# DLRM tower: redistribution of the left-factor and X0-transpose evacuations between PSUM banks ps6 and ps7 and between ScalarE and VectorE

A Trainium2 kernel in raw Bass, reviewed for correctness before it was run.

## The reference

~~~python
import numpy as np
import jax
import jax.numpy as jnp
def _softmax(x, axis=-1):
    return jax.nn.softmax(x, axis=axis)
def _gelu(x):
    return jax.nn.gelu(x, approximate=True)
def _silu(x):
    return jax.nn.silu(x)
def _sigmoid(x):
    return jax.nn.sigmoid(x)
def _layernorm(x, axis=-1, eps=1e-05):
    m = jnp.mean(x, axis=axis, keepdims=True)
    v = jnp.var(x, axis=axis, keepdims=True)
    return (x - m) / jnp.sqrt(v + eps)
def _scatter_add(tgt, idx, src, axis=0):
    return tgt.at[idx].add(src)
def _segment_sum(src, seg, n):
    return jax.ops.segment_sum(src, seg, n)
kernel_name = 'mk_dlrm_tower_d1_rec_r8_7ca2cd'
def setup_inputs(seed: int=0):
    np.random.seed(seed)
    _w = jnp.asarray
    def _rec_inputs():
        import jax
        import jax.numpy as jnp
        _tk = jax.random.key(seed)
        dense_ctx = jax.random.normal(jax.random.fold_in(_tk, 190), (512, 16), jnp.float32)
        ids = jnp.stack([jax.random.randint(jax.random.fold_in(_tk, 200 + f), (512,), 0, v, jnp.int32) for f, v in enumerate([1000, 1000, 1000, 1000, 125000, 1250, 1000, 1000, 1250, 1250, 1000, 12500, 12500, 125000, 1000, 1000, 12500, 12500, 1000, 1000, 125000, 12500, 1250, 125000])], axis=1)
        tbl_0 = 0.05 * jax.random.normal(jax.random.fold_in(_tk, 500 + 0), (1000, 16), jnp.float32)
        tbl_1 = 0.05 * jax.random.normal(jax.random.fold_in(_tk, 500 + 1), (1000, 16), jnp.float32)
        tbl_2 = 0.05 * jax.random.normal(jax.random.fold_in(_tk, 500 + 2), (1000, 16), jnp.float32)
        tbl_3 = 0.05 * jax.random.normal(jax.random.fold_in(_tk, 500 + 3), (1000, 16), jnp.float32)
        tbl_4 = 0.05 * jax.random.normal(jax.random.fold_in(_tk, 500 + 4), (125000, 16), jnp.float32)
        tbl_5 = 0.05 * jax.random.normal(jax.random.fold_in(_tk, 500 + 5), (1250, 16), jnp.float32)
        tbl_6 = 0.05 * jax.random.normal(jax.random.fold_in(_tk, 500 + 6), (1000, 16), jnp.float32)
        tbl_7 = 0.05 * jax.random.normal(jax.random.fold_in(_tk, 500 + 7), (1000, 16), jnp.float32)
        tbl_8 = 0.05 * jax.random.normal(jax.random.fold_in(_tk, 500 + 8), (1250, 16), jnp.float32)
        tbl_9 = 0.05 * jax.random.normal(jax.random.fold_in(_tk, 500 + 9), (1250, 16), jnp.float32)
        tbl_10 = 0.05 * jax.random.normal(jax.random.fold_in(_tk, 500 + 10), (1000, 16), jnp.float32)
        tbl_11 = 0.05 * jax.random.normal(jax.random.fold_in(_tk, 500 + 11), (12500, 16), jnp.float32)
        tbl_12 = 0.05 * jax.random.normal(jax.random.fold_in(_tk, 500 + 12), (12500, 16), jnp.float32)
        tbl_13 = 0.05 * jax.random.normal(jax.random.fold_in(_tk, 500 + 13), (125000, 16), jnp.float32)
        tbl_14 = 0.05 * jax.random.normal(jax.random.fold_in(_tk, 500 + 14), (1000, 16), jnp.float32)
        tbl_15 = 0.05 * jax.random.normal(jax.random.fold_in(_tk, 500 + 15), (1000, 16), jnp.float32)
        tbl_16 = 0.05 * jax.random.normal(jax.random.fold_in(_tk, 500 + 16), (12500, 16), jnp.float32)
        tbl_17 = 0.05 * jax.random.normal(jax.random.fold_in(_tk, 500 + 17), (12500, 16), jnp.float32)
        tbl_18 = 0.05 * jax.random.normal(jax.random.fold_in(_tk, 500 + 18), (1000, 16), jnp.float32)
        tbl_19 = 0.05 * jax.random.normal(jax.random.fold_in(_tk, 500 + 19), (1000, 16), jnp.float32)
        tbl_20 = 0.05 * jax.random.normal(jax.random.fold_in(_tk, 500 + 20), (125000, 16), jnp.float32)
        tbl_21 = 0.05 * jax.random.normal(jax.random.fold_in(_tk, 500 + 21), (12500, 16), jnp.float32)
        tbl_22 = 0.05 * jax.random.normal(jax.random.fold_in(_tk, 500 + 22), (1250, 16), jnp.float32)
        tbl_23 = 0.05 * jax.random.normal(jax.random.fold_in(_tk, 500 + 23), (125000, 16), jnp.float32)
        _rk = jax.random.fold_in(_tk, 7)
        W_top1 = 0.0693375 * jax.random.normal(jax.random.fold_in(_tk, 801), (208, 512), jnp.float32)
        W_top2 = 0.0441942 * jax.random.normal(jax.random.fold_in(_tk, 802), (512, 256), jnp.float32)
        W_top3 = 0.0625 * jax.random.normal(jax.random.fold_in(_tk, 803), (256, 1), jnp.float32)
        b_top1 = jnp.zeros((512,), jnp.float32)
        b_top2 = jnp.zeros((256,), jnp.float32)
        return (dense_ctx, ids, tbl_0, tbl_1, tbl_2, tbl_3, tbl_4, tbl_5, tbl_6, tbl_7, tbl_8, tbl_9, tbl_10, tbl_11, tbl_12, tbl_13, tbl_14, tbl_15, tbl_16, tbl_17, tbl_18, tbl_19, tbl_20, tbl_21, tbl_22, tbl_23, W_top1, b_top1, W_top2, b_top2, W_top3)
    dense_ctx, ids, tbl_0, tbl_1, tbl_2, tbl_3, tbl_4, tbl_5, tbl_6, tbl_7, tbl_8, tbl_9, tbl_10, tbl_11, tbl_12, tbl_13, tbl_14, tbl_15, tbl_16, tbl_17, tbl_18, tbl_19, tbl_20, tbl_21, tbl_22, tbl_23, W_top1, b_top1, W_top2, b_top2, W_top3 = _rec_inputs()
    def _L0_rec_setup():
        import jax, jax.numpy as jnp
        import numpy as np
        B, F, D = (512, 24, 16)
        LAYER_SIZES = [64, 64, 64]
        def _cin_forward(X0, Ws):
            F_ = X0.shape[1]
            Xk = X0
            outs = []
            for W in Ws:
                H_prev = Xk.shape[1]
                Wr = W.reshape(F_, H_prev, W.shape[1])
                Xk = jnp.einsum('bfd,bhd,fho->bod', X0, Xk, Wr)
                outs.append(Xk.sum(axis=2))
            return jnp.concatenate(outs, axis=1)
        key = jax.random.key(seed)
        k0, k1, k2, k3 = jax.random.split(key, 4)
        X0 = jax.random.normal(k0, (B, F, D), dtype=jnp.float32)
        prev = F
        Ws = []
        for k, h in zip((k1, k2, k3), LAYER_SIZES):
            Ws.append(jax.random.normal(k, (prev * F, h), dtype=jnp.float32) * 0.01)
            prev = h
        return {'X0': X0, 'W0': Ws[0], 'W1': Ws[1], 'W2': Ws[2]}
    _L0_rec_all = _L0_rec_setup()
    _L0_rec_in = {k: v for k, v in _L0_rec_all.items() if k in ('W0', 'W1', 'W2')}
    del _L0_rec_all
    return {'dense_ctx': dense_ctx, 'ids': ids, 'tbl_0': tbl_0, 'tbl_1': tbl_1, 'tbl_2': tbl_2, 'tbl_3': tbl_3, 'tbl_4': tbl_4, 'tbl_5': tbl_5, 'tbl_6': tbl_6, 'tbl_7': tbl_7, 'tbl_8': tbl_8, 'tbl_9': tbl_9, 'tbl_10': tbl_10, 'tbl_11': tbl_11, 'tbl_12': tbl_12, 'tbl_13': tbl_13, 'tbl_14': tbl_14, 'tbl_15': tbl_15, 'tbl_16': tbl_16, 'tbl_17': tbl_17, 'tbl_18': tbl_18, 'tbl_19': tbl_19, 'tbl_20': tbl_20, 'tbl_21': tbl_21, 'tbl_22': tbl_22, 'tbl_23': tbl_23, 'W_top1': W_top1, 'b_top1': b_top1, 'W_top2': W_top2, 'b_top2': b_top2, 'W_top3': W_top3, 'L0_rec_W0': _L0_rec_in['W0'], 'L0_rec_W1': _L0_rec_in['W1'], 'L0_rec_W2': _L0_rec_in['W2']}
def reference(dense_ctx, ids, tbl_0, tbl_1, tbl_2, tbl_3, tbl_4, tbl_5, tbl_6, tbl_7, tbl_8, tbl_9, tbl_10, tbl_11, tbl_12, tbl_13, tbl_14, tbl_15, tbl_16, tbl_17, tbl_18, tbl_19, tbl_20, tbl_21, tbl_22, tbl_23, W_top1, b_top1, W_top2, b_top2, W_top3, L0_rec_W0, L0_rec_W1, L0_rec_W2):
    import jax
    import jax.numpy as jnp
    def _L0_rec_ref(X0, W0, W1, W2):
        import jax, jax.numpy as jnp
        import numpy as np
        B, F, D = (512, 24, 16)
        LAYER_SIZES = [64, 64, 64]
        def _cin_forward(X0, Ws):
            F_ = X0.shape[1]
            Xk = X0
            outs = []
            for W in Ws:
                H_prev = Xk.shape[1]
                Wr = W.reshape(F_, H_prev, W.shape[1])
                Xk = jnp.einsum('bfd,bhd,fho->bod', X0, Xk, Wr)
                outs.append(Xk.sum(axis=2))
            return jnp.concatenate(outs, axis=1)
        return _cin_forward(X0, (W0, W1, W2))
    e = jnp.stack([tbl_0[ids[:, 0]], tbl_1[ids[:, 1]], tbl_2[ids[:, 2]], tbl_3[ids[:, 3]], tbl_4[ids[:, 4]], tbl_5[ids[:, 5]], tbl_6[ids[:, 6]], tbl_7[ids[:, 7]], tbl_8[ids[:, 8]], tbl_9[ids[:, 9]], tbl_10[ids[:, 10]], tbl_11[ids[:, 11]], tbl_12[ids[:, 12]], tbl_13[ids[:, 13]], tbl_14[ids[:, 14]], tbl_15[ids[:, 15]], tbl_16[ids[:, 16]], tbl_17[ids[:, 17]], tbl_18[ids[:, 18]], tbl_19[ids[:, 19]], tbl_20[ids[:, 20]], tbl_21[ids[:, 21]], tbl_22[ids[:, 22]], tbl_23[ids[:, 23]]], axis=1)
    z = _L0_rec_ref(e, L0_rec_W0, L0_rec_W1, L0_rec_W2)
    z = z.reshape(z.shape[0], -1)
    h = jnp.concatenate([z, dense_ctx], axis=1)
    h = jnp.maximum(h @ W_top1 + b_top1, 0.0)
    h = jnp.maximum(h @ W_top2 + b_top2, 0.0)
    y = h @ W_top3
    return y
_drawn_inputs = setup_inputs
def setup_inputs(seed=0):
    import zlib
    import numpy as np
    out = dict(_drawn_inputs(seed))
    spreads = {'b_top1': (0.0, 0.1), 'b_top2': (0.0, 0.1)}
    factors = {'tbl_0': 8.0,
     'tbl_1': 8.0,
     'tbl_2': 8.0,
     'tbl_3': 8.0,
     'tbl_4': 8.0,
     'tbl_5': 8.0,
     'tbl_6': 8.0,
     'tbl_7': 8.0,
     'tbl_8': 8.0,
     'tbl_9': 8.0,
     'tbl_10': 8.0,
     'tbl_11': 8.0,
     'tbl_12': 8.0,
     'tbl_13': 8.0,
     'tbl_14': 8.0,
     'tbl_15': 8.0,
     'tbl_16': 8.0,
     'tbl_17': 8.0,
     'tbl_18': 8.0,
     'tbl_19': 8.0,
     'tbl_20': 8.0,
     'tbl_21': 8.0,
     'tbl_22': 8.0,
     'tbl_23': 8.0,
     'L0_rec_W0': 8.0,
     'L0_rec_W1': 8.0,
     'L0_rec_W2': 8.0}
    for name, (base, spread) in spreads.items():
        noise = np.random.default_rng([zlib.crc32(name.encode()), seed]).standard_normal(out[name].shape)
        drawn = base * np.exp(spread * noise) if base else spread * noise
        out[name] = jnp.asarray(drawn.astype(out[name].dtype))
    for name, factor in factors.items():
        out[name] = (out[name] * factor).astype(out[name].dtype)
    return out
~~~

## The kernel before

This version passed the check below.

~~~python
from contextlib import ExitStack
import numpy as np
import concourse.bass as bass
from concourse import mybir
B, F, D = 512, 24, 16
H = 64
PARTS = 3
XR = PARTS * F
TILES = B // 128
PAIRS = 2 * TILES
HB = 32
N = HB * D
LAST = TILES - 1
KD = F // 2 + 1
KC = 5
C1 = -(-KD // KC)
U2 = 8
V2 = 16
I2, J2 = F // U2, H // V2
GB = 8
GP = HB // GB
FH = F // 2
GC = (FH + 1) * GB
M1, M2 = 512, 256
Q1, Q2 = M1 // 128, M2 // 128
HEAD = 20
def dlrm_tower(nc, ids, tables, dense_t, w0a, w0b, w1, w2, wt1, bt1, wt2, bt2, wt3,
               sel_a1, sel_b1, sel_x0, sel_n, eye_f, eye_b, mask, x1_rows, out):
    f32, bf16, i32 = mybir.dt.float32, mybir.dt.bfloat16, mybir.dt.int32
    ALU, ACT, AX = mybir.AluOpType, mybir.ActivationFunctionType, mybir.AxisListType
    L1_OPS, OPS = 3, 3 + 2 * I2
    SLOTS = [(0, 1), (2, 3), (0, 1), (2,), (3,), (0,), (1,), (2,), (3,)]
    def ops(p, idx):
        if isinstance(p, int) and p == -1:
            return idx + 1
        n = p * OPS + (idx + L1_OPS + 1)
        return n - L1_OPS if isinstance(p, int) and p == PAIRS - 1 else n
    def slot_free(p, idx):
        first, last = isinstance(p, int) and p <= 0, isinstance(p, int) and p == PAIRS - 1
        if idx in (0, 1):
            if first:
                return None if p == -1 else ops(-1, 2)
            return ops(p - 1, (6, 8)[idx])
        if idx == 2:
            return ops(p, 0)
        if idx in (3, 4):
            return ops(p - 1, 8) if last else ops(p, 1)
        if idx in (5, 6):
            return ops(p - 1, 6) if last else ops(p, 2)
        return ops(p, idx - 4)
    AUX6 = ["T1", "X0n_e", "X2T_e", "G1_e", "X0n_o", "X2T_o", "G1_o"]
    AUX7 = ["T0", "A1_e0", "A1_e1", "G0_e", "A1_o0", "A1_o1", "G0_o"]
    PRE6, PRE7 = 3, 3
    def aux6(t, name):
        order = [x for x in AUX6 if x[0] != "T"] if isinstance(t, int) else AUX6
        return t * len(AUX6) + (PRE6 + order.index(name) + 1)
    def aux7(t, name):
        order = [x for x in AUX7 if x[0] == "G"] if isinstance(t, int) else AUX7
        return t * len(AUX7) + (PRE7 + order.index(name) + 1)
    with ExitStack() as ctx:
        def sb(name, shape, dt=f32):
            return ctx.enter_context(nc.sbuf_tensor(name, shape, dt))
        def psum(name, shape):
            return ctx.enter_context(nc.psum_tensor(name, shape, f32))
        def sem(name):
            return ctx.enter_context(nc.semaphore(name))
        ids_sb = sb("ids_sb", [128, TILES, F], i32)
        w0a_sb = sb("w0a_sb", [128, C1, H])
        w0b_sb = sb("w0b_sb", [128, C1, H])
        w0_sb = sb("w0_sb", [128, C1, H])
        w1_sb = sb("w1_sb", [128, I2, J2, H])
        w2_sb = sb("w2_sb", [128, FH, H])
        wt1a_sb = sb("wt1a_sb", [128, M1])
        wt1b_sb = sb("wt1b_sb", [H + D, M1])
        wt2_sb = sb("wt2_sb", [128, Q1, M2])
        wt3_sb = sb("wt3_sb", [128, Q2])
        bt1_sb = sb("bt1_sb", [128, Q1])
        bt2_sb = sb("bt2_sb", [128, Q2])
        sel_a1_sb = sb("sel_a1_sb", [XR, 128], bf16)
        sel_b1_sb = sb("sel_b1_sb", [XR, C1, 128], bf16)
        sel_x0_sb = sb("sel_x0_sb", [XR, I2, 128], bf16)
        sel_n_sb = sb("sel_n_sb", [XR, F], bf16)
        eye_f_sb = sb("eye_f_sb", [128, 128])
        eye_b_sb = sb("eye_b_sb", [128, 128], bf16)
        mask_sb = sb("mask_sb", [128, GB])
        emb = sb("emb", [128, TILES, F, D])
        rest = sb("rest", [128, D, F])
        parts = sb("parts", [128, D, PARTS, F], bf16)
        x0t = sb("x0t", [XR, PAIRS * 2 * N], bf16)
        a1 = sb("a1", [128, 2, 2, N])
        z1a = sb("z1a", [128, 2, 2, N])
        z1b = sb("z1b", [128, 2, N])
        x1_sb = sb("x1_sb", [128, N])
        bx = sb("bx", [128, 2, 2, J2, N])
        z2 = sb("z2", [128, I2, 2, J2, N])
        x2_sb = sb("x2_sb", [128, N])
        x2t = sb("x2t", [128, GP, 128])
        bd = sb("bd", [128, 2 * GP, 2, FH + 1, GB])
        g_sb = sb("g_sb", [128, 2, FH + 1, PAIRS, HB])
        s1 = sb("s1", [128, PAIRS, HB])
        in_a = sb("in_a", [128, PAIRS, 2, HB])
        in_b = sb("in_b", [H + D, PAIRS, 2, HB])
        h1 = z2[:, 0, 0]
        h2 = z2[:, 0, 1, 0:Q2]
        y_sb = sb("y_sb", [1, B])
        ring = psum("ring", [128, 4, N])
        x1_ps = psum("x1_ps", [128, N])
        x2_ps = psum("x2_ps", [128, N])
        ps6 = psum("ps6", [128, N])
        ps7 = psum("ps7", [128, N])
        ids_in = sem("ids_in")
        consts_in = sem("consts_in")
        w0_in = sem("w0_in")
        w_in = sem("w_in")
        head_landed = sem("head_landed")
        landed = [sem("landed_%d" % t) for t in range(TILES)]
        split_step = sem("split_step")
        parts_ready = sem("parts_ready")
        w0_ready = sem("w0_ready")
        reps_ready = sem("reps_ready")
        z_ready = sem("z_ready")
        x1_done = sem("x1_done")
        l2_done = sem("l2_done")
        s1_ready = sem("s1_ready")
        b_copied = sem("b_copied")
        x1_stored = sem("x1_stored_0"), sem("x1_stored_1")
        b_ready = sem("b_ready_0"), sem("b_ready_1")
        aux6_full, aux6_free = sem("aux6_full"), sem("aux6_free")
        aux7_full, aux7_free = sem("aux7_full"), sem("aux7_free")
        x0t_ready = sem("x0t_ready")
        a1_ready = sem("a1_ready")
        bd_ready = sem("bd_ready")
        sum_cols = sem("sum_cols")
        x2_copied = sem("x2_copied")
        x2t_ready = sem("x2t_ready")
        g_ready = sem("g_ready")
        z3_done = sem("z3_done")
        in_ready_v = sem("in_ready_v")
        z3_ready_v, z3_ready_a = sem("z3_ready_v"), sem("z3_ready_a")
        h1_done = sem("h1_done")
        h1_ready_v, h1_ready_a = sem("h1_ready_v"), sem("h1_ready_a")
        h2_done = sem("h2_done")
        h2_ready_v, h2_ready_a = sem("h2_ready_v"), sem("h2_ready_a")
        y_done, y_ready, y_out = sem("y_done"), sem("y_ready"), sem("y_out")
        block = ctx.enter_context(nc.Block())
        def split(builder, engine, t, first, end, turn, final):
            e = emb[:, t, first:end].rearrange("p f d -> p d f")
            left = rest[:, :, first:end]
            hi, mid, lo = (parts[:, :, k, first:end] for k in range(PARTS))
            builder.tensor_copy(hi, e).then_inc(split_step, 1)
            engine.wait_ge(split_step, 3 * turn + 1)
            builder.tensor_tensor(left, e, hi, ALU.subtract).then_inc(split_step, 1)
            engine.wait_ge(split_step, 3 * turn + 2)
            builder.tensor_copy(mid, left).then_inc(split_step, 1)
            engine.wait_ge(split_step, 3 * turn + 3)
            step = builder.tensor_tensor(lo, left, mid, ALU.subtract)
            if final:
                step.then_inc(parts_ready, 1)
        def x0t_pieces(t, part, bank):
            at = x0t[:, t * 4 * N:(t + 1) * 4 * N] if isinstance(t, int) else x0t[:, bass.ds(t * (4 * N), 4 * N)]
            dst = at.rearrange("r (q d b) -> r q d b", q=4, b=HB)[:, :, 8 * part:8 * part + 8]
            src = bank[:].bitcast(bf16)[0:XR, :].rearrange("r (d q b) -> r q d b", q=4, b=HB)
            return [(dst[:, q], src[:, q]) for q in range(4)]
        @block.sync
        def _(sp):
            sp.dma_start(ids_sb[:], ids).then_inc(ids_in, 16)
            for dst, src in ((eye_b_sb, eye_b), (sel_a1_sb, sel_a1), (sel_b1_sb, sel_b1), (sel_x0_sb, sel_x0)):
                sp.dma_start(dst[:], src).then_inc(consts_in, 16)
            for dst, src in ((w0a_sb, w0a), (w0b_sb, w0b)):
                sp.dma_start(dst[:], src).then_inc(w0_in, 16)
            for dst, src in ((w1_sb[:], w1), (sel_n_sb[:], sel_n), (mask_sb[:], mask), (eye_f_sb[:], eye_f),
                             (w2_sb[:], w2),
                             (wt1a_sb[:], wt1[0:128]), (wt1b_sb[:], wt1[128:2 * H + H + D]),
                             (wt2_sb[:], wt2), (wt3_sb[:], wt3), (bt1_sb[:], bt1), (bt2_sb[:], bt2),
                             (in_b[H:H + D].rearrange("p a s b -> p (a s b)"), dense_t)):
                sp.dma_start(dst, src).then_inc(w_in, 16)
            for p in range(PAIRS):
                if p:
                    sp.wait_ge(b_ready[0], 16 * p)
                    sp.wait_ge(b_ready[1], 16 * p)
                if p >= 2:
                    sp.wait_ge(z_ready, ops(p - 2, OPS - 1))
                sp.wait_ge(b_copied, p + 1)
                for s in range(2):
                    sp.dma_start(x1_rows[p, s].rearrange("v j n -> j v n"), x1_sb[s * H:(s + 1) * H])\
                        .then_inc(x1_stored[s], 16)
                for s in range(2):
                    sp.wait_ge(x1_stored[s], 16 * (p + 1))
                    src = x1_rows[p, s:s + 1].rearrange("a v j n -> a v (j n)").to_broadcast([U2, V2, J2 * N])
                    sp.dma_start(bx[:, p % 2, s], src).then_inc(b_ready[s], 16)
            sp.wait_ge(y_ready, 1)
            sp.dma_start(out, y_sb[:]).then_inc(y_out, 16)
            sp.wait_ge(y_out, 16)
        @block.gpsimd
        def _(pool):
            pool.wait_ge(ids_in, 16)
            for t in range(TILES):
                for f in range(F):
                    nc.gpsimd.indirect_dma_start(
                        out=emb[:, t, f, :], out_offset=None, in_=tables[f][:, :],
                        in_offset=bass.IndirectOffsetOnAxis(ap=ids_sb[:, t, f:f + 1], axis=0),
                    ).then_inc(head_landed if t == 0 and f < HEAD else landed[t], 16)
                if t:
                    pool.wait_ge(landed[t], 16 * F)
                    pool.wait_ge(x0t_ready, 2 * t)
                    split(nc.gpsimd, pool, t, 0, F, t + 1, True)
        @block.vector
        def _(dve):
            def layer1(p, idx, q):
                if idx == 0:
                    if not (isinstance(p, int) and p == -1):
                        dve.wait_ge(x1_done, p + 1)
                    dve.wait_ge(a1_ready, p * 2 + 4)
                dve.wait_ge(reps_ready, ops(p, idx))
                b = SLOTS[idx][0]
                if idx < 2:
                    left = a1[:, q, idx].rearrange("p (a n) -> p a n", a=1).to_broadcast([128, 2, N])
                    nc.vector.tensor_tensor(z1a[:, idx], ring[:, b:b + 2], left, ALU.mult).then_inc(z_ready, 1)
                else:
                    nc.vector.tensor_tensor(z1b[:], ring[:, b:b + 2], a1[:, q], ALU.mult).then_inc(z_ready, 1)
            def layer2(p, i, s, q):
                if i == 0:
                    dve.wait_ge(b_ready[s], p * 16 + 16)
                if s == 0 and not (isinstance(p, int) and p == 0):
                    dve.wait_ge(l2_done, p * I2 + (i + 1 - I2))
                idx = L1_OPS + 2 * i + s
                dve.wait_ge(reps_ready, ops(p, idx))
                b = SLOTS[idx][0]
                x0 = ring[:, b:b + 1].to_broadcast([128, J2, N])
                nc.vector.tensor_tensor(z2[:, i, s], x0, bx[:, q, s], ALU.mult).then_inc(z_ready, 1)
            def sum_x1(p):
                dve.wait_ge(b_copied, p + 1)
                at = s1[:, p] if isinstance(p, int) else s1[:, bass.ds(p, 1)].rearrange("p a b -> p (a b)")
                nc.vector.reduce_sum(at, x1_ps[:].rearrange("p (d b) -> p b d", b=HB), AX.X).then_inc(s1_ready, 1)
            def period(p, q, last=False):
                if not last:
                    for idx in range(L1_OPS):
                        layer1(p, idx, 1 - q)
                for i in range(I2):
                    for s in range(2):
                        layer2(p, i, s, q)
                    if i == 1 and not last:
                        sum_x1(p + 1)
            def x0t_copy(t, count):
                dve.wait_ge(aux6_full, count)
                for dst, src in x0t_pieces(t, 1, ps6):
                    cp = nc.vector.tensor_copy(dst, src)
                cp.then_inc(aux6_free, 1)
                dve.wait_ge(aux6_free, count)
                dve.sem_inc(x0t_ready, 1)
            dve.wait_ge(w_in, 16 * 12)
            nc.vector.tensor_copy(bd[:, :, :, FH, :].rearrange("p q c b -> p (q c) b"),
                                  mask_sb[:].rearrange("p (a b) -> p a b", a=1).to_broadcast([128, 4 * GP, GB]))\
                .then_inc(sum_cols, 1)
            dve.wait_ge(w0_in, 32)
            nc.vector.tensor_tensor(w0_sb[:], w0a_sb[:], w0b_sb[:], ALU.add).then_inc(w0_ready, 1)
            dve.wait_ge(head_landed, 16 * HEAD)
            split(nc.vector, dve, 0, 0, HEAD, 0, False)
            dve.wait_ge(landed[0], 16 * (F - HEAD))
            split(nc.vector, dve, 0, HEAD, F, 1, True)
            x0t_copy(0, 1)
            def a1_copy(q):
                dve.wait_ge(aux6_full, 2 + q)
                nc.vector.tensor_copy(a1[:, q, 1], ps6[:]).then_inc(aux6_free, 1)
                dve.wait_ge(aux6_free, 2 + q)
                dve.sem_inc(a1_ready, 1)
            a1_copy(0)
            for idx in range(L1_OPS):
                layer1(-1, idx, 0)
            a1_copy(1)
            sum_x1(0)
            period(0, 0)
            with dve.Fori(0, LAST) as t:
                x0t_copy(t + 1, aux6(t, "T1"))
                period(t * 2 + 1, 1)
                period(t * 2 + 2, 0)
            period(PAIRS - 1, 1, last=True)
            for s in range(2):
                nc.vector.tensor_copy(in_a[0:H, :, s, :], s1[s * H:(s + 1) * H])
            for first, end in ((0, PAIRS - 1), (PAIRS - 1, PAIRS)):
                dve.wait_ge(g_ready, 2 * end)
                for s in range(2):
                    cp = nc.vector.tensor_copy(in_a[H:2 * H, first:end, s, :], g_sb[H:2 * H, s, FH, first:end])
                cp.then_inc(in_ready_v, 1)
            dve.wait_ge(z3_done, 1)
            nc.vector.tensor_copy(in_b[0:H, :, 1, :],
                                  x2_ps[H:2 * H, 0:PAIRS * HB].rearrange("p (a b) -> p a b", b=HB))\
                .then_inc(z3_ready_v, 1)
            for q in range(1, Q1, 2):
                dve.wait_ge(h1_done, q + 1)
                nc.vector.tensor_scalar(h1[:, q], ring[:, q], bt1_sb[:, q:q + 1], 0.0,
                                        ALU.add, ALU.max).then_inc(h1_ready_v, 1)
            dve.wait_ge(h2_done, 2)
            nc.vector.tensor_scalar(h2[:, 1], x2_ps[:], bt2_sb[:, 1:2], 0.0, ALU.add, ALU.max)\
                .then_inc(h2_ready_v, 1)
            dve.wait_ge(y_done, 1)
            nc.vector.tensor_copy(y_sb[:], ps6[0:1, :]).then_inc(y_ready, 1)
        @block.tensor
        def _(pe):
            def cols(p, s):
                return x0t[:, p * (2 * N) + s * N:p * (2 * N) + (s + 1) * N] if isinstance(p, int) else \
                    x0t[:, bass.ds(p * (2 * N) + s * N, N)]
            def select(dst, sel, p, s):
                return nc.tensor.matmul(dst, sel, cols(p, s), start=True, stop=True)
            def reps(p, idx):
                free = slot_free(p, idx)
                if free is not None:
                    pe.wait_ge(z_ready, free)
                if idx < 2:
                    todo = [(sel_b1_sb[:, c], idx) for c in range(2)]
                elif idx == 2:
                    todo = [(sel_b1_sb[:, 2], s) for s in range(2)]
                else:
                    i, s = divmod(idx - L1_OPS, 2)
                    todo = [(sel_x0_sb[:, i], s)]
                for b, (sel, s) in zip(SLOTS[idx], todo):
                    mm = select(ring[:, b], sel, p + 1 if idx < L1_OPS else p, s)
                mm.then_inc(reps_ready, 1)
            def halves(acc, w, z, first, final):
                for s in range(2):
                    mm = nc.tensor.matmul(acc[s * H:(s + 1) * H, :], w, z(s), start=first, stop=final)
                return mm
            def main1(p, c):
                if c == 0:
                    pe.wait_ge(z_ready, ops(p, 1))
                    if not (isinstance(p, int) and p == -1):
                        pe.wait_ge(s1_ready, p + 1)
                if c == 2:
                    pe.wait_ge(z_ready, ops(p, 2))
                mm = halves(x1_ps, w0_sb[:, c], lambda s: z1b[:, s] if c == 2 else z1a[:, s, c], c == 0, c == 2)
                if c == 2:
                    mm.then_inc(x1_done, 1)
            def main2(p, i, j):
                if j == 0:
                    pe.wait_ge(z_ready, ops(p, L1_OPS + 2 * i + 1))
                    if i == 0 and not (isinstance(p, int) and p == 0):
                        pe.wait_ge(x2_copied, p * 1)
                mm = halves(x2_ps, w1_sb[:, i, j], lambda s: z2[:, i, s, j],
                            (i, j) == (0, 0), (i, j) == (I2 - 1, J2 - 1))
                if j == J2 - 1:
                    mm.then_inc(l2_done, 1)
            def transposes(tiles, part, count):
                bank, free = ((ps7, aux7_free), (ps6, aux6_free))[part]
                pe.wait_ge(parts_ready, tiles)
                if not (isinstance(count, int) and count == 1):
                    pe.wait_ge(free, count - 1)
                for d in range(8):
                    tp = nc.tensor.transpose(bank[:].bitcast(bf16)[0:XR, d * 128:(d + 1) * 128],
                                             parts[:, 8 * part + d].rearrange("p a f -> p (a f)"), eye_b_sb[:])
                tp.then_inc((aux7_full, aux6_full)[part], 1)
            def left_factor(p, s, count, parts_in, bank=7):
                bank, full, free = (ps7, aux7_full, aux7_free) if bank == 7 else (ps6, aux6_full, aux6_free)
                pe.wait_ge(x0t_ready, parts_in)
                pe.wait_ge(free, count - 1)
                select(bank[:], sel_a1_sb[:], p, s).then_inc(full, 1)
            def x0_by_column(p, count):
                pe.wait_ge(aux6_free, count - 1)
                for s in range(2):
                    for g in range(GP):
                        by_group = x0t[:].rearrange("r (m g) -> r g m", g=GP)[:, g]
                        at = p * (2 * 128) + s * 128
                        c = by_group[:, at:at + 128] if isinstance(p, int) else by_group[:, bass.ds(at, 128)]
                        q = s * GP + g
                        mm = nc.tensor.matmul(ps6[:, q * F:(q + 1) * F], c, sel_n_sb[:], start=True, stop=True)
                mm.then_inc(aux6_full, 1)
            def x2_by_column(p, count):
                pe.wait_ge(x2_copied, p + 1)
                pe.wait_ge(aux6_free, count - 1)
                for g in range(GP):
                    c = x2_sb[:].rearrange("r (m g) -> r g m", g=GP)[:, g]
                    tp = nc.tensor.transpose(ps6[:, g * 128:(g + 1) * 128], c, eye_f_sb[:])
                tp.then_inc(aux6_full, 1)
            def outer_sums(p, count6, count7):
                pe.wait_ge(x2t_ready, p + 1)
                pe.wait_ge(bd_ready, p + 1)
                for g in range(GP):
                    if g == 0:
                        pe.wait_ge(aux7_free, count7 - 1)
                    if g == 2:
                        pe.wait_ge(aux6_free, count6 - 1)
                    bank = (ps7, ps6)[g // 2]
                    for s in range(2):
                        at = (g % 2 * 2 + s) * GC
                        for c in range(2):
                            mm = nc.tensor.matmul(bank[c * H:(c + 1) * H, at:at + GC], x2t[:, g, s * H:(s + 1) * H],
                                                  bd[:, s * GP + g, c].rearrange("p k b -> p (k b)"),
                                                  start=True, stop=True)
                    if g == 1:
                        mm.then_inc(aux7_full, 1)
                    if g == 3:
                        mm.then_inc(aux6_full, 1)
            def early(p, t, x, last=False):
                if not last:
                    reps(p, 1)
                main2(p - 1, 1, 2)
                if not last:
                    reps(p, 2)
                main2(p - 1, 1, 3)
                reps(p, 3)
                reps(p, 4)
                if not last:
                    main1(p, 0)
                reps(p, 5)
                reps(p, 6)
                if not last:
                    main1(p, 1)
                main2(p - 1, 2, 0)
                main2(p - 1, 2, 1)
                reps(p, 7)
                main2(p - 1, 2, 2)
                main2(p - 1, 2, 3)
                reps(p, 8)
                if not last:
                    main1(p, 2)
                x2_by_column(p - 1, aux6(t, "X2T_" + x))
                main2(p, 0, 0)
                outer_sums(p - 1, aux6(t, "G1_" + x), aux7(t, "G0_" + x))
            def late(p, t, x, last=False):
                main2(p, 0, 1)
                main2(p, 0, 2)
                if x == "e" and not last:
                    transposes(t + 2, 0, aux7(t, "T0"))
                    transposes(t + 2, 1, aux6(t, "T1"))
                main2(p, 0, 3)
                if x == "e" and not last:
                    main2(p, 1, 0)
                if not last:
                    left_factor(p + 2, 0, aux7(t, "A1_%s0" % x), t * 2 + 4)
                    reps(p + 1, 0)
                main2(p, 1, 1 if x == "e" and not last else 0)
                if not last:
                    left_factor(p + 2, 1, aux7(t, "A1_%s1" % x), t * 2 + 4)
                x0_by_column(p, aux6(t, "X0n_" + x))
                if x == "o" or last:
                    main2(p, 1, 1)
            def mlp_in_a(q, first=0):
                end = PAIRS if first else PAIRS - 1
                nc.tensor.matmul(ring[:, q, first * 2 * HB:end * 2 * HB], wt1a_sb[:, q * 128:(q + 1) * 128],
                                 in_a[:, first:end].rearrange("p a s b -> p (a s b)"), start=(first == 0), stop=False)
            pe.wait_ge(consts_in, 16 * 4)
            transposes(1, 0, 1)
            transposes(1, 1, 1)
            left_factor(0, 0, 2, 2)
            left_factor(0, 1, 2, 2, bank=6)
            for idx in range(L1_OPS):
                reps(-1, idx)
            pe.wait_ge(w0_ready, 1)
            for c in range(C1):
                main1(-1, c)
            left_factor(1, 0, 3, 2)
            left_factor(1, 1, 3, 2, bank=6)
            for idx in range(5):
                reps(0, idx)
            main1(0, 0)
            reps(0, 5)
            reps(0, 6)
            main1(0, 1)
            main1(0, 2)
            reps(0, 7)
            reps(0, 8)
            pe.wait_ge(w_in, 16 * 12)
            main2(0, 0, 0)
            with pe.Fori(0, LAST) as t:
                late(t * 2, t, "e")
                early(t * 2 + 1, t, "e")
                late(t * 2 + 1, t, "o")
                early(t * 2 + 2, t, "o")
            p = PAIRS - 1
            late(p - 1, LAST, "e", last=True)
            early(p, LAST, "e", last=True)
            late(p, LAST, "o", last=True)
            main2(p, 1, 2)
            main2(p, 1, 3)
            for j in range(J2):
                main2(p, 2, j)
            pe.wait_ge(in_ready_v, 1)
            mlp_in_a(0)
            x2_by_column(p, aux6(LAST, "X2T_o"))
            mlp_in_a(1)
            outer_sums(p, aux6(LAST, "G1_o"), aux7(LAST, "G0_o"))
            mlp_in_a(2)
            mlp_in_a(3)
            pe.wait_ge(g_ready, 2 * PAIRS)
            for k in range(FH):
                for s, bank in enumerate((x1_ps, x2_ps)):
                    mm = nc.tensor.matmul(bank[s * H:(s + 1) * H, 0:PAIRS * HB], w2_sb[:, k],
                                          g_sb[:, s, k].rearrange("p a b -> p (a b)"),
                                          start=(k == 0), stop=(k == FH - 1))
            mm.then_inc(z3_done, 1)
            pe.wait_ge(in_ready_v, 2)
            for q in range(Q1):
                mlp_in_a(q, PAIRS - 1)
            pe.wait_ge(z3_ready_a, 1)
            pe.wait_ge(z3_ready_v, 1)
            for q in range(Q1):
                nc.tensor.matmul(ring[:, q], wt1b_sb[:, q * 128:(q + 1) * 128],
                                 in_b[:].rearrange("p a s b -> p (a s b)"), start=False, stop=True)\
                    .then_inc(h1_done, 1)
            for m, bank in enumerate((x1_ps, x2_ps)):
                for q in range(Q1):
                    if m == 0:
                        pe.wait_ge((h1_ready_a, h1_ready_v)[q % 2], q // 2 + 1)
                    mm = nc.tensor.matmul(bank[:], wt2_sb[:, q, m * 128:(m + 1) * 128], h1[:, q],
                                          start=(q == 0), stop=(q == Q1 - 1))
                mm.then_inc(h2_done, 1)
            for m in range(Q2):
                pe.wait_ge((h2_ready_a, h2_ready_v)[m], 1)
                mm = nc.tensor.matmul(ps6[0:1, :], wt3_sb[:, m:m + 1], h2[:, m], start=(m == 0), stop=(m == Q2 - 1))
            mm.then_inc(y_done, 1)
        @block.scalar
        def _(act):
            def copy(dst, src):
                return nc.scalar.activation(dst, src, ACT.Copy)
            def x0t_copy(t, count):
                act.wait_ge(aux7_full, count)
                for dst, src in x0t_pieces(t, 0, ps7):
                    cp = copy(dst, src)
                cp.then_inc(aux7_free, 1)
                act.wait_ge(aux7_free, count)
                act.sem_inc(x0t_ready, 1)
            def a1_copy(parity, s, count):
                act.wait_ge(aux7_full, count)
                copy(a1[:, parity, s], ps7[:]).then_inc(aux7_free, 1)
                act.wait_ge(aux7_free, count)
                act.sem_inc(a1_ready, 1)
            def b_copy(p):
                act.wait_ge(x1_done, p + 1)
                if not (isinstance(p, int) and p == 0):
                    for s in range(2):
                        act.wait_ge(x1_stored[s], p * 16)
                copy(x1_sb[:], x1_ps[:]).then_inc(b_copied, 1)
            def bd_build(t, p, name):
                act.wait_ge(aux6_full, aux6(t, name))
                for b in range(GB):
                    cp = nc.scalar.activation(bd[:, :, :, 0:FH, b].rearrange("p q c k -> p (q c) k"),
                                              ps6[:, 0:2 * GP * F].rearrange("p (q k) -> p q k", k=FH),
                                              ACT.Copy, scale=mask_sb[:, b:b + 1])
                cp.then_inc(aux6_free, 1)
                act.wait_ge(aux6_free, aux6(t, name))
                act.sem_inc(bd_ready, 1)
            def x2_copy(p):
                act.wait_ge(l2_done, p * I2 + I2)
                copy(x2_sb[:], x2_ps[:]).then_inc(x2_copied, 1)
            def x2t_copy(t, name):
                act.wait_ge(aux6_full, aux6(t, name))
                copy(x2t[:].rearrange("p g c -> p (g c)"), ps6[:]).then_inc(aux6_free, 1)
                act.wait_ge(aux6_free, aux6(t, name))
                act.sem_inc(x2t_ready, 1)
            def g_copy(t, p, odd):
                x = "eo"[odd]
                for part, (bank, full, free, count) in enumerate((
                        (ps7, aux7_full, aux7_free, aux7(t, "G0_" + x)), (ps6, aux6_full, aux6_free, aux6(t, "G1_" + x)))):
                    act.wait_ge(full, count)
                    src = bank[:, 0:4 * GC].rearrange("p (g m b) -> p m b g", g=2, b=GB)
                    dst = g_sb[:].rearrange("p s k a (b g) -> p (s k) (a b) g", g=GP)
                    dst = dst[:, :, p * GB:(p + 1) * GB] if isinstance(p, int) else dst[:, :, bass.ds(p * GB, GB)]
                    dst = dst[:, :, :, 2 * part:2 * part + 2]
                    copy(dst, src).then_inc(free, 1)
                    act.wait_ge(free, count)
                    act.sem_inc(g_ready, 1)
            def early(p, t, odd, last=False):
                x2_copy(p - 1)
                if not last:
                    b_copy(p + 1)
                x2t_copy(t, "X2T_" + "eo"[odd])
                g_copy(t, p - 1, odd)
            def late(p, t, odd, last=False):
                x = "eo"[odd]
                if not last:
                    if not odd:
                        x0t_copy(t + 1, aux7(t, "T0"))
                    for s in range(2):
                        a1_copy(odd, s, aux7(t, "A1_%s%d" % (x, s)))
                bd_build(t, p, "X0n_" + x)
            x0t_copy(0, 1)
            a1_copy(0, 0, 2)
            b_copy(0)
            a1_copy(1, 0, 3)
            b_copy(1)
            act.wait_ge(w_in, 16 * 12)
            act.wait_ge(sum_cols, 1)
            with act.Fori(0, LAST) as t:
                late(t * 2, t, 0)
                early(t * 2 + 1, t, 0)
                late(t * 2 + 1, t, 1)
                early(t * 2 + 2, t, 1)
            late(PAIRS - 2, LAST, 0, True)
            early(PAIRS - 1, LAST, 0, last=True)
            late(PAIRS - 1, LAST, 1, True)
            x2_copy(PAIRS - 1)
            x2t_copy(LAST, "X2T_o")
            g_copy(LAST, PAIRS - 1, 1)
            act.wait_ge(z3_done, 1)
            copy(in_b[0:H, :, 0, :], x1_ps[0:H, 0:PAIRS * HB].rearrange("p (a b) -> p a b", b=HB))\
                .then_inc(z3_ready_a, 1)
            for q in range(0, Q1, 2):
                act.wait_ge(h1_done, q + 1)
                nc.scalar.activation(h1[:, q], ring[:, q], ACT.Relu, bias=bt1_sb[:, q:q + 1])\
                    .then_inc(h1_ready_a, 1)
            act.wait_ge(h2_done, 1)
            nc.scalar.activation(h2[:, 0], x1_ps[:], ACT.Relu, bias=bt2_sb[:, 0:1]).then_inc(h2_ready_a, 1)
def _field_pairs():
    rows = []
    for c in range(C1):
        for p in range(128):
            k, f = c * KC + p // F, p % F
            ok = p < KC * F and (k < KD - 1 or (k == KD - 1 and f < F // 2))
            rows.append((f, (f + k) % F) if ok else None)
    return rows
def kernel(**inputs):
    import ml_dtypes
    import concourse.bacc as _bacc
    from concourse.bass_utils import run_bass_kernel_spmd as _run
    x = {k: np.asarray(v) for k, v in inputs.items()}
    bf = ml_dtypes.bfloat16
    w0 = x["L0_rec_W0"]
    w0a = np.zeros((C1 * 128, H), w0.dtype)
    w0b = np.zeros((C1 * 128, H), w0.dtype)
    sel_b1 = np.zeros((F, C1, 128), bf)
    for r, fh in enumerate(_field_pairs()):
        if fh is None:
            continue
        f, h = fh
        w0a[r] = w0[f * F + h]
        if f != h:
            w0b[r] = w0[h * F + f]
        sel_b1[h, r // 128, r % 128] = 1
    by_block = lambda w: np.ascontiguousarray(w.reshape(C1, 128, H).transpose(1, 0, 2))
    w1 = x["L0_rec_W1"].reshape(I2, U2, J2, V2, H).transpose(1, 3, 0, 2, 4).reshape(128, I2, J2, H)
    w2 = x["L0_rec_W2"].reshape(2, FH, H, H).transpose(0, 2, 1, 3).reshape(2 * H, FH, H)
    sel_a1 = np.zeros((F, 128), bf)
    sel_x0 = np.zeros((F, I2, 128), bf)
    for p in range(KC * F):
        sel_a1[p % F, p] = 1
    for i in range(I2):
        for p in range(128):
            sel_x0[U2 * i + p // V2, i, p] = 1
    three = lambda a: np.concatenate([a] * PARTS, axis=0)
    mask = np.zeros((128, GB), np.float32)
    for p in range(128):
        mask[p, p % GB] = 1
    arrays = {
        "ids": x["ids"].reshape(TILES, 128, F).transpose(1, 0, 2),
        "dense_t": x["dense_ctx"].T,
        "w0a": by_block(w0a), "w0b": by_block(w0b), "w1": w1, "w2": w2,
        "wt1": x["W_top1"], "bt1": x["b_top1"].reshape(Q1, 128).T,
        "wt2": x["W_top2"].reshape(Q1, 128, M2).transpose(1, 0, 2), "bt2": x["b_top2"].reshape(Q2, 128).T,
        "wt3": x["W_top3"].reshape(Q2, 128).T,
        "sel_a1": three(sel_a1), "sel_b1": three(sel_b1), "sel_x0": three(sel_x0),
        "sel_n": three(np.eye(F, dtype=bf)), "eye_f": np.eye(128, dtype=np.float32),
        "eye_b": np.eye(128, dtype=bf), "mask": mask,
    }
    for f in range(F):
        arrays[f"tbl_{f}"] = x[f"tbl_{f}"]
    arrays = {k: np.ascontiguousarray(v) for k, v in arrays.items()}
    nc = _bacc.Bacc("TRN2", target_bir_lowering=False, num_devices=1)
    aps = {k: nc.dram_tensor(k, v.shape, mybir.dt.from_np(v.dtype), kind="ExternalInput").ap()
           for k, v in arrays.items()}
    out = nc.dram_tensor("y", (B, 1), mybir.dt.float32, kind="ExternalOutput").ap()
    x1_rows = nc.dram_tensor("x1_rows", (PAIRS, 2, V2, J2, N), mybir.dt.float32).ap()
    tables = [aps.pop(f"tbl_{f}") for f in range(F)]
    dlrm_tower(nc, tables=tables, x1_rows=x1_rows, out=out.rearrange("b o -> o b"), **aps)
    r = _run(nc, [arrays], core_ids=[0])
    return r.results[0]["y"]
~~~

## The change

In the steady loop, each pair's two left factors now go to separate banks. Half 0 goes to `ps7` and is copied out by ScalarE; half 1 goes to `ps6` and is copied out by VectorE, so TensorE can issue both back to back. In exchange ScalarE takes both halves of the transposed-X0 copy, and the two transposes are spread between second-layer matmuls. The `AUX6`/`AUX7` turn tables are reordered and resized to match, and the preamble follows the same bank assignment.

~~~diff
--- before.py
+++ after.py
@@ -47,13 +47,13 @@
             return ops(p - 1, 8) if last else ops(p, 1)
         if idx in (5, 6):
             return ops(p - 1, 6) if last else ops(p, 2)
         return ops(p, idx - 4)
-    AUX6 = ["T1", "X0n_e", "X2T_e", "G1_e", "X0n_o", "X2T_o", "G1_o"]
-    AUX7 = ["T0", "A1_e0", "A1_e1", "G0_e", "A1_o0", "A1_o1", "G0_o"]
+    AUX6 = ["T1", "A1_e1", "X0n_e", "X2T_e", "G1_e", "A1_o1", "X0n_o", "X2T_o", "G1_o"]
+    AUX7 = ["T0", "A1_e0", "G0_e", "A1_o0", "G0_o"]
     PRE6, PRE7 = 3, 3
     def aux6(t, name):
-        order = [x for x in AUX6 if x[0] != "T"] if isinstance(t, int) else AUX6
+        order = [x for x in AUX6 if x[0] in "XG"] if isinstance(t, int) else AUX6
         return t * len(AUX6) + (PRE6 + order.index(name) + 1)
     def aux7(t, name):
         order = [x for x in AUX7 if x[0] == "G"] if isinstance(t, int) else AUX7
         return t * len(AUX7) + (PRE7 + order.index(name) + 1)
@@ -127,8 +127,9 @@
         b_ready = sem("b_ready_0"), sem("b_ready_1")
         aux6_full, aux6_free = sem("aux6_full"), sem("aux6_free")
         aux7_full, aux7_free = sem("aux7_full"), sem("aux7_free")
         x0t_ready = sem("x0t_ready")
+        x0t_half = sem("x0t_half")
         a1_ready = sem("a1_ready")
         bd_ready = sem("bd_ready")
         sum_cols = sem("sum_cols")
         x2_copied = sem("x2_copied")
@@ -240,15 +241,13 @@
                     for s in range(2):
                         layer2(p, i, s, q)
                     if i == 1 and not last:
                         sum_x1(p + 1)
-            def x0t_copy(t, count):
+            def a1_copy(parity, count):
                 dve.wait_ge(aux6_full, count)
-                for dst, src in x0t_pieces(t, 1, ps6):
-                    cp = nc.vector.tensor_copy(dst, src)
-                cp.then_inc(aux6_free, 1)
+                nc.vector.tensor_copy(a1[:, parity, 1], ps6[:]).then_inc(aux6_free, 1)
                 dve.wait_ge(aux6_free, count)
-                dve.sem_inc(x0t_ready, 1)
+                dve.sem_inc(a1_ready, 1)
             dve.wait_ge(w_in, 16 * 12)
             nc.vector.tensor_copy(bd[:, :, :, FH, :].rearrange("p q c b -> p (q c) b"),
                                   mask_sb[:].rearrange("p (a b) -> p a b", a=1).to_broadcast([128, 4 * GP, GB]))\
                 .then_inc(sum_cols, 1)
@@ -257,23 +256,25 @@
             dve.wait_ge(head_landed, 16 * HEAD)
             split(nc.vector, dve, 0, 0, HEAD, 0, False)
             dve.wait_ge(landed[0], 16 * (F - HEAD))
             split(nc.vector, dve, 0, HEAD, F, 1, True)
-            x0t_copy(0, 1)
-            def a1_copy(q):
-                dve.wait_ge(aux6_full, 2 + q)
-                nc.vector.tensor_copy(a1[:, q, 1], ps6[:]).then_inc(aux6_free, 1)
-                dve.wait_ge(aux6_free, 2 + q)
-                dve.sem_inc(a1_ready, 1)
-            a1_copy(0)
+            dve.wait_ge(aux6_full, 1)
+            for dst, src in x0t_pieces(0, 1, ps6):
+                cp = nc.vector.tensor_copy(dst, src)
+            cp.then_inc(x0t_half, 1)
+            dve.wait_ge(x0t_half, 1)
+            dve.sem_inc(aux6_free, 1)
+            dve.sem_inc(x0t_ready, 1)
+            a1_copy(0, 2)
             for idx in range(L1_OPS):
                 layer1(-1, idx, 0)
-            a1_copy(1)
+            a1_copy(1, 3)
             sum_x1(0)
             period(0, 0)
             with dve.Fori(0, LAST) as t:
-                x0t_copy(t + 1, aux6(t, "T1"))
+                a1_copy(0, aux6(t, "A1_e1"))
                 period(t * 2 + 1, 1)
+                a1_copy(1, aux6(t, "A1_o1"))
                 period(t * 2 + 2, 0)
             period(PAIRS - 1, 1, last=True)
             for s in range(2):
                 nc.vector.tensor_copy(in_a[0:H, :, s, :], s1[s * H:(s + 1) * H])
@@ -347,10 +348,10 @@
                 for d in range(8):
                     tp = nc.tensor.transpose(bank[:].bitcast(bf16)[0:XR, d * 128:(d + 1) * 128],
                                              parts[:, 8 * part + d].rearrange("p a f -> p (a f)"), eye_b_sb[:])
                 tp.then_inc((aux7_full, aux6_full)[part], 1)
-            def left_factor(p, s, count, parts_in, bank=7):
-                bank, full, free = (ps7, aux7_full, aux7_free) if bank == 7 else (ps6, aux6_full, aux6_free)
+            def left_factor(p, s, count, parts_in):
+                bank, full, free = ((ps7, aux7_full, aux7_free), (ps6, aux6_full, aux6_free))[s]
                 pe.wait_ge(x0t_ready, parts_in)
                 pe.wait_ge(free, count - 1)
                 select(bank[:], sel_a1_sb[:], p, s).then_inc(full, 1)
             def x0_by_column(p, count):
@@ -415,24 +416,25 @@
                 x2_by_column(p - 1, aux6(t, "X2T_" + x))
                 main2(p, 0, 0)
                 outer_sums(p - 1, aux6(t, "G1_" + x), aux7(t, "G0_" + x))
             def late(p, t, x, last=False):
+                turn = x == "e" and not last
                 main2(p, 0, 1)
+                if turn:
+                    transposes(t + 2, 0, aux7(t, "T0"))
                 main2(p, 0, 2)
-                if x == "e" and not last:
-                    transposes(t + 2, 0, aux7(t, "T0"))
+                if turn:
                     transposes(t + 2, 1, aux6(t, "T1"))
                 main2(p, 0, 3)
-                if x == "e" and not last:
+                if turn:
                     main2(p, 1, 0)
                 if not last:
                     left_factor(p + 2, 0, aux7(t, "A1_%s0" % x), t * 2 + 4)
+                    left_factor(p + 2, 1, aux6(t, "A1_%s1" % x), t * 2 + 4)
                     reps(p + 1, 0)
-                main2(p, 1, 1 if x == "e" and not last else 0)
-                if not last:
-                    left_factor(p + 2, 1, aux7(t, "A1_%s1" % x), t * 2 + 4)
+                main2(p, 1, 1 if turn else 0)
                 x0_by_column(p, aux6(t, "X0n_" + x))
-                if x == "o" or last:
+                if not turn:
                     main2(p, 1, 1)
             def mlp_in_a(q, first=0):
                 end = PAIRS if first else PAIRS - 1
                 nc.tensor.matmul(ring[:, q, first * 2 * HB:end * 2 * HB], wt1a_sb[:, q * 128:(q + 1) * 128],
@@ -440,16 +442,16 @@
             pe.wait_ge(consts_in, 16 * 4)
             transposes(1, 0, 1)
             transposes(1, 1, 1)
             left_factor(0, 0, 2, 2)
-            left_factor(0, 1, 2, 2, bank=6)
+            left_factor(0, 1, 2, 2)
             for idx in range(L1_OPS):
                 reps(-1, idx)
             pe.wait_ge(w0_ready, 1)
             for c in range(C1):
                 main1(-1, c)
             left_factor(1, 0, 3, 2)
-            left_factor(1, 1, 3, 2, bank=6)
+            left_factor(1, 1, 3, 2)
             for idx in range(5):
                 reps(0, idx)
             main1(0, 0)
             reps(0, 5)
@@ -510,18 +512,19 @@
         @block.scalar
         def _(act):
             def copy(dst, src):
                 return nc.scalar.activation(dst, src, ACT.Copy)
-            def x0t_copy(t, count):
+            def x0t_copy(t, part, count):
+                bank, full, free = ((ps7, aux7_full, aux7_free), (ps6, aux6_full, aux6_free))[part]
+                act.wait_ge(full, count)
+                for dst, src in x0t_pieces(t, part, bank):
+                    cp = copy(dst, src)
+                cp.then_inc(free, 1)
+                act.wait_ge(free, count)
+                act.sem_inc(x0t_ready, 1)
+            def a1_copy(parity, count):
                 act.wait_ge(aux7_full, count)
-                for dst, src in x0t_pieces(t, 0, ps7):
-                    cp = copy(dst, src)
-                cp.then_inc(aux7_free, 1)
-                act.wait_ge(aux7_free, count)
-                act.sem_inc(x0t_ready, 1)
-            def a1_copy(parity, s, count):
-                act.wait_ge(aux7_full, count)
-                copy(a1[:, parity, s], ps7[:]).then_inc(aux7_free, 1)
+                copy(a1[:, parity, 0], ps7[:]).then_inc(aux7_free, 1)
                 act.wait_ge(aux7_free, count)
                 act.sem_inc(a1_ready, 1)
             def b_copy(p):
                 act.wait_ge(x1_done, p + 1)
@@ -567,16 +570,16 @@
             def late(p, t, odd, last=False):
                 x = "eo"[odd]
                 if not last:
                     if not odd:
-                        x0t_copy(t + 1, aux7(t, "T0"))
-                    for s in range(2):
-                        a1_copy(odd, s, aux7(t, "A1_%s%d" % (x, s)))
+                        x0t_copy(t + 1, 0, aux7(t, "T0"))
+                        x0t_copy(t + 1, 1, aux6(t, "T1"))
+                    a1_copy(odd, aux7(t, "A1_%s0" % x))
                 bd_build(t, p, "X0n_" + x)
-            x0t_copy(0, 1)
-            a1_copy(0, 0, 2)
+            x0t_copy(0, 0, 1)
+            a1_copy(0, 2)
             b_copy(0)
-            a1_copy(1, 0, 3)
+            a1_copy(1, 3)
             b_copy(1)
             act.wait_ge(w_in, 16 * 12)
             act.wait_ge(sum_cols, 1)
             with act.Fori(0, LAST) as t:
~~~

## The check

The check is the build for the chip, then a run in the instruction-level simulator with its race detector on. The run must end, and the outputs must be finite and agree with the reference within bounds. The ways it can end:

A. it passes
B. a data race: two accesses to the same memory (SBUF, PSUM or DRAM) that nothing orders, a PSUM bank conflict among them
C. a semaphore race: a wait that different increments can meet, or an increment or clear that is not ordered with a wait and can change what the wait sees
D. deadlock or hang: instructions wait on each other for ever, whether the build finds the cycle, the simulator stops, or the run times out
E. NaN or inf turns up in an output or on the way
F. wrong values: finite, but they differ from the reference by more than the check allows
G. a read of memory that was never written or still holds another tile's data, or an access out of bounds
H. the build refuses the kernel: no space, an operand or instruction that the hardware rules do not allow, or a check of the builder such as low-precision accumulation
I. the chip stops the program with an error

## The review, before the run

**Turn counts, ps6.** The preamble fills the bank three times: `transposes(1, 1, 1)`, `left_factor(0, 1, 2, 2)` and `left_factor(1, 1, 3, 2)`. That matches `PRE6 = 3`.
- In trip 0, TensorE's order is T1=4, A1_e1=5, X0n_e=6, X2T_e=7, G1_e=8, A1_o1=9, X0n_o=10, X2T_o=11, G1_o=12. The next T1 is 9+4=13.
- This is the order of calls in `late`/`early`. After three trips the count is 30.
- The tail filter `x[0] in "XG"` gives X0n_e=31 through G1_o=36, with A1 and T dropped. TensorE and ScalarE both skip them when `last`.

**Turn counts, ps7.** The preamble gives 3. Each trip runs T0=4, A1_e0=5, G0_e=6, A1_o0=7, G0_o=8, then 9. The tail gives 19 and 20. ScalarE is the only consumer and follows the same order.

**ps6 with two consumers.** Every producer waits for `count - 1` on `aux6_free`, and each consumer waits for its own `count` on `aux6_full`. Fills and frees therefore alternate strictly. ScalarE frees T1, VectorE frees A1, and ScalarE frees X0n/X2T/G1. No wait can be met by the wrong increment, and no two engines are on the bank at once.

**Preamble VectorE copy.** The last of four copies increments `x0t_half`. VectorE waits for it, then runs `dve.sem_inc(aux6_free, 1)` and `dve.sem_inc(x0t_ready, 1)`. Only the last copy signals, as in the passing version. `a1_copy(0, 2)` and `a1_copy(1, 3)` bring `aux6_free` to 3, which T1=4 needs.

**a1_ready, now fed by two engines in the loop.** `dve.wait_ge(a1_ready, p * 2 + 4)` for p=1 needs 6. VectorE has already made exactly 3 of those increments in program order, so the wait forces ScalarE's third.
- ScalarE cannot have its next increment stand in. A1_o0 comes from TensorE after `early(2t+1)`, which waited on `z_ready` from layer 1 of that pair.
- The totals are 8+8=16, and the last wait (p=6) asks for 16. The passing preamble already mixed the two engines in this way.

**a1 hazards.** For the read after write, VectorE waits on `aux6_free` for its own copy, and on `a1_ready` for ScalarE's. For the write after read, parity 0 for pair 2t+2 is overwritten only after a fill that TensorE issues after `main1(2t-1, 2)`. That matmul waited for the last layer-1 read of the parity. The two halves are disjoint bytes.

**x0t and parts.** In the loop ScalarE makes both `x0t_ready` increments in order. Tile t+1 is complete at 2t+4, which both left factors wait for. `reps(p + 1, 0)` now follows both. GpSimd's `x0t_ready >= 2*t` still means that both transposes of the previous tile have been read.

**Deadlock.** VectorE now blocks at the head of each period on A1, which lies later on TensorE than T1 did.
- Before A1_e1, TensorE in `late` needs only `z_ready` from period 2t, `parts_ready`, the frees of the earlier turns on both banks, and ScalarE's T0/T1 copies. Period 2t finishes without `late(2t)`: its reps, `x1_done`, `l2_done` and `b_copied` all come from `early(2t)` or the preamble.
- The odd half has the same shape: period 2t+1 needs nothing from `late(2t+1)`.
- ScalarE's order T0, T1, A1_e0, X0n_e matches TensorE's. X0n_e waits for VectorE's A1 free, and VectorE is already waiting for that fill.

**Other checks.** `late` issues each `main2` once, in the old order, in all three cases. A1 writes all 128x512 of ps6 before the full read. The Copy of bf16 pieces is the one already used for part 0, so numerics are unchanged. One more semaphore is used, and no memory is added. All call sites match the new signatures.

**Least trusted place.** `a1_ready` with two unordered increments per pair, and the mix of `sem_inc` and `then_inc` on `aux6_free`. Both close above.

A 0.91, B 0.02, C 0.03, D 0.02, E 0.00, F 0.01, G 0.00, H 0.01, I 0.00

Forecast: A

## The result

The version passed the check.

## Which parts matter

Each of these was run through the same check:

- the change without its part at lines 514 to 578 (from `def x0t_copy(t, count):`) of the kernel before: was refused by the build ("ValueError: 'A1_e1' is not in list /   line 512, in dlrm_tower: @block.scalar /   line 585, in _: late(t * 2, t, 0)")

## Why

The version passed, so the question is what holds it together. The riskiest place is `ps6`, which already changed consumer inside each loop trip and now does so more often, once for each A1 fill.

**Turns on `ps6`.** TensorE fills the bank in the order listed in `AUX6`. Before each numbered fill after the first it waits for `count - 1` on `aux6_free`, and each consumer waits for its own `count` on `aux6_full`. Fill n+1 therefore cannot start before copy n is counted as done, whichever engine made that copy.

The numbers fit. The preamble makes three fills (`PRE6 = 3`), and each of the three trips makes nine, so 30 turns are spent at the end of the loop. The tail begins at `X0n_e` = 31.

**The tail filter.** `if x[0] in "XG"` drops both `T1` and the two A1 entries, because `late(..., last=True)` fills neither.

Had the old `x[0] != "T"` stayed, `X0n_e` in the tail would be 27 + 3 + 2 = 32. In code order, TensorE waits in `x0_by_column` for `aux6_free` >= 31, and its fill comes after that wait. ScalarE's `bd_build` waits for `aux6_full` >= 32 and only then increments `aux6_free`. With 30 frees made, both would stand still. This slip was not run.

**ScalarE's order in `late`.** It copies T0, then T1, then A1_e0. TensorE does both transposes, and only then does `left_factor` wait for `x0t_ready` at `t * 2 + 4`, which needs both copies.

If `a1_copy` stood before the T1 copy, ScalarE would wait for A1_e0. That fill lies behind TensorE's wait for the T1 copy, so the two would lock. This slip was not run.

**`a1_ready` from two engines.** `dve.wait_ge(a1_ready, p * 2 + 4)` needs one increment from each engine per pair. VectorE's own increment precedes the wait in its program, so the missing one must come from ScalarE.

ScalarE cannot run a pair ahead. The next left factor lies after `early` in TensorE's order (in the preamble, after `main1`), and that step waits on `z_ready` from that layer 1. The total is 8 + 8 = 16, which is the last value asked for.

**VectorE at the head of a period.** It waits for A1 before the period's work. Before that fill, TensorE needs nothing from VectorE later than the period just finished; its other waits in `late` are on `parts_ready` and on increments that ScalarE makes. That period needs nothing from the `late` that holds the fill, so no cycle closes.

**Overwriting `a1`.** A parity is refilled only after TensorE has passed `main1(p, 2)` for the pair that last used it. That step waits on `z_ready` for all three layer-1 products.

**The run with a part left out.** Without the ScalarE part, the build stopped with "'A1_e1' is not in list". The old `late` still asked `aux7` for a name that had moved to `AUX6`. This shows that the tables and ScalarE's callers must change together, and that name lookup catches this mismatch before simulation.

It says nothing of the other parts. Whether `x0t_half` is needed, whether the new order of `reps(p + 1, 0)` matters, and whether the change is faster are not settled.

## On a chip

A simulator pass does not show the timing on a chip, where two engines on one PSUM bank and quadrant at once raise an error and can corrupt data, as the Trainium skill's "PSUM — Partial Sum Buffer" states. The code keeps the numbered turns on `ps6` to one engine at a time through `aux6_full` and `aux6_free`, with each batch of copies signalled only by its last, so it relies on the earlier copies having finished by then. No chip run and no timing is shown.

## The review in hindsight

The forecast was right. The deciding step was counting the `ps6` turns to 30 and checking that the tail filter resumes at 31. With it went the check that TensorE reaches each A1 fill without needing the VectorE period that waits for it.

The deadlock paragraph has gaps that are real but harmless. It says that everything it lists comes from `early(2t)` or the preamble, but `reps(2t, 0)` lies in `late(2t-1)` and the `x1_done` that layer 1 needs comes from `early(2t-1)`; both are before `late(2t)`. It also omits `a1_ready`, whose ScalarE increment comes from `late(2t-1)`. Further, the paragraph lists what period 2t waits for as "its reps, `x1_done`, `l2_done` and `b_copied`", and leaves out `b_ready`, which `layer2` also waits on. That chain runs through the sync engine: `b_copied` >= p + 1, the stores and, from p = 2, `z_ready` of pair p - 2. For p = 2t, `b_copy(2t)` belongs to the preamble or to `early(2t-1)`, so `late(2t)` is not needed and the conclusion stands.

## What to carry to other kernels

When work moves between banks that are shared by numbered turns, recount every turn: preamble, each loop trip, and the tail where some turns are skipped. Change the table, the producer and every consumer together; the run without ScalarE's part was refused because one caller still used a name that had left its table. For each consumer that moved, compare its order of waits with the producer's order of fills.
